# A change to a kernel

A Trainium2 kernel in Tile for eight cores. Each change is traced through the code before it is run; then its result is given, and at the end why.

## The inputs

From the reference program:

~~~python
kernel_name = 'mk_cond_seq_d1_seqx_r2_d9c5c8'
~~~

The reference program's inputs, by name, type and shape, before any split over the cores:

~~~text
x: bfloat16 [2, 2048, 512]
cond_1024: bfloat16 [2, 512]
L0_cond_Wc: bfloat16 [512, 3072]
L0_cond_bc: bfloat16 [3072]
L0_cond_Wq: bfloat16 [512, 512]
L0_cond_bq: bfloat16 [512]
L0_cond_Wk: bfloat16 [512, 512]
L0_cond_bk: bfloat16 [512]
L0_cond_Wv: bfloat16 [512, 512]
L0_cond_bv: bfloat16 [512]
L0_cond_Wo: bfloat16 [512, 512]
L0_cond_bo: bfloat16 [512]
L0_cond_W1: bfloat16 [512, 2048]
L0_cond_b1: bfloat16 [2048]
L0_cond_W2: bfloat16 [2048, 512]
L0_cond_b2: bfloat16 [512]
~~~

## The kernel

This version passes the check below.

~~~python
import contextlib
from concourse import bass, mybir
from concourse.libnrt import (
    TRN2_NUM_CORES_PER_NODE,
    PhysicalAddress,
    get_dma_mask_from_physical,
    logical_to_physical_core_id,
)
from concourse.kernels.custom_comms.operand import DstId, remote_transfer
BF = mybir.dt.bfloat16
F32 = mybir.dt.float32
ALU = mybir.AluOpType
AF = mybir.ActivationFunctionType
ET = mybir.EngineType
NODE = TRN2_NUM_CORES_PER_NODE
GROUPS = [list(range(8))]
S = 2048
H = 512
EPS = 1e-5
QB = 512
NQB = S // QB
NCH = 4
PSUM = bass.MemoryType.PSUM
def input_shard_spec():
    return {}
def _phys(arm, rank):
    node_id_4 = arm.node_id_4
    lg = arm.logical % NODE
    return logical_to_physical_core_id(lg - lg % 8 + rank, node_id_4 & 1, trn_type="TRN2")
def _pick(ps, pd, taken, n):
    free = get_dma_mask_from_physical(ps, pd) & ~taken
    mine = [e for e in range(16) if free >> e & 1][:n]
    assert len(mine) == n, (ps, pd, hex(free))
    return sum(1 << e for e in mine)
def kernel(tc, ins, outs):
    nc = tc.nc
    out = outs[0]
    ins = {k: v[(slice(None),) * len(v.shape)] for k, v in ins.items()}
    x = ins["x"].rearrange("b s f -> (b s) f")
    Wc, bc = ins["L0_cond_Wc"], ins["L0_cond_bc"]
    cond = ins["cond_1024"]
    Wq, Wk, Wv, Wo = (ins["L0_cond_W" + n] for n in "qkvo")
    bq, bk, bv, bo = (ins["L0_cond_b" + n] for n in "qkvo")
    W1, b1, W2, b2 = (ins["L0_cond_" + n] for n in ("W1", "b1", "W2", "b2"))
    pid = nc.sync.partition_id()
    bat = nc.sync.snap(pid // 4)
    grp = nc.sync.snap(pid % 4)
    es = contextlib.ExitStack()
    with es:
        es.enter_context(tc.manual_schedule(engines={ET.PE, ET.Activation, ET.SP, ET.DVE, ET.Pool}))
        cst = es.enter_context(tc.tile_pool(name="cst", bufs=1))
        sm = es.enter_context(tc.tile_pool(name="sm", bufs=6))
        pp = es.enter_context(tc.tile_pool(name="pp", bufs=6))
        yp = es.enter_context(tc.tile_pool(name="yp", bufs=2))
        ps_s = es.enter_context(tc.tile_pool(name="ps_s", bufs=3, space=PSUM))
        ps_a = es.enter_context(tc.tile_pool(name="ps_a", bufs=1, space=PSUM))
        ps_m = es.enter_context(tc.tile_pool(name="ps_m", bufs=1, space=PSUM))
        early = contextlib.ExitStack()
        def T(shape, dt, name):
            return cst.tile(shape, dt, name=name)
        def mm(o, l, r, a, z, **kw):
            nc.tensor.matmul(o, l, r, start=a, stop=z, **kw)
        def bank(shape, dt):
            return ps_m.tile(shape, dt, name="ps")
        kT = [T([128, 512], BF, f"kT{c}") for c in range(NCH)]
        kS = [T([128, 512], BF, f"kS{c}") for c in range(NCH)]
        qT = [T([128, 512], BF, f"qT{c}") for c in range(NCH)]
        qS = [T([128, 512], BF, f"qS{c}") for c in range(NCH)]
        va = [T([128, 4, 4, 33], BF, f"va{c}") for c in range(NCH)]
        xnT = [T([128, 4, 512], BF, f"xnT{c}") for c in range(NCH)]
        wcg = T([128, 4, 4 * H], BF, "wcg")
        wo = T([128, 4, H], BF, "wo")
        w1 = T([128, 4, 2048], BF, "w1")
        w2 = T([128, 16, H], BF, "w2")
        b1T = T([128, 16], BF, "b1T")
        bcT = T([128, 24], BF, "bcT")
        bcast = T([128, 4, H], BF, "bcast")
        xo = T([128, NQB, H], BF, "xo")
        gath = T([128, NQB, 8, H], BF, "gath")
        yall = T([128, NQB, 4, 128], BF, "yall")
        bqkv = T([128, 3], BF, "bqkv")
        wmk = T([128, 4, 128], BF, "wmk")
        wmq = T([128, 4, 128], BF, "wmq")
        wmv = T([128, 4, 128], BF, "wmv")
        cT = T([128, 4], BF, "cT")
        xs = early.enter_context(tc.tile_pool(name="xs", bufs=16))
        ea = early.enter_context(tc.tile_pool(name="ea", bufs=1))
        xw = early.enter_context(tc.tile_pool(name="xw", bufs=4))
        wca = ea.tile([128, 4, 1024], BF, name="wca")
        wqkv = [ea.tile([128, 4, 128], BF, name=f"w{n}") for n in "qkv"]
        Wcv = Wc.rearrange("(k p) n -> p k n", p=128)
        bcv = bc.rearrange("(j p) -> p j", p=128)
        nc.scalar.dma_start(out=wca[:, :, 0:512], in_=Wcv[:, :, 0:512])
        tiny = T([128, 1], F32, "tiny")
        nc.vector.memset(tiny[:], 0.0)
        nc.scalar.activation(tiny[:], tiny[:], AF.Exp)
        xt = {}
        def load_x(t):
            xt[t] = xs.tile([128, H], BF, name="xx")
            nc.sync.dma_start(out=xt[t][:], in_=x[bass.ds(bat * S + t * 128, 128), :])
        def load_w(i, W):
            nc.sync.dma_start(out=wqkv[i][:], in_=W.rearrange("(k p) n -> p k n", p=128)[:, :, bass.ds(grp * 128, 128)])
        load_x(0)
        nc.sync.dma_start(out=cT[:], in_=cond[bass.ds(bat, 1), :].rearrange("o (k p) -> p (o k)", p=128))
        for t in range(1, 4):
            load_x(t)
        nc.sync.dma_start(out=wca[:, :, 512:1024], in_=Wcv[:, :, 512:1024])
        nc.sync.dma_start(out=bcT[:, 0:8], in_=bcv[:, 0:8])
        load_w(1, Wk)
        load_w(0, Wq)
        for i, bb in ((1, bk), (0, bq), (2, bv)):
            nc.sync.dma_start(out=bqkv[:, i:i + 1], in_=bb[bass.ds(grp * 128, 128)].unsqueeze(1))
        load_x(4)
        load_x(5)
        load_w(2, Wv)
        for t in range(6, 16):
            load_x(t)
        ident = T([128, 128], BF, "ident")
        nc.gpsimd.memset(ident[:], 0.0)
        nc.gpsimd.affine_select(out=ident[:], in_=ident[:], compare_op=ALU.not_equal, fill=1.0,
                                base=0, pattern=[[-1, 128]], channel_multiplier=1)
        mhalf = T([128, 4], F32, "mhalf")
        nc.gpsimd.memset(mhalf[:], -0.5)
        for c in range(NCH):
            nc.gpsimd.memset(va[c][:, :, :, 32:33], 1.0)
        warm = T([128, 512], BF, "warm")
        wps = [ps_a.tile([128, 512], F32, name="acc")]
        def warmup(n):
            ps = wps[0]
            for _ in range(n):
                mm(ps[:], warm[:, 0:128], warm[:], True, True)
        c6T = T([128, 24], F32, "c6T")
        def cond_cols(j0, j1, w, wo_):
            ps = bank([128, 512], F32)
            for j in range(j0, j1):
                for k in range(4):
                    mm(ps[:, j - j0:j - j0 + 1], w[:, k, j * 128 - wo_:(j + 1) * 128 - wo_], sT[:, k:k + 1], k == 0, k == 3)
            nc.vector.tensor_add(c6T[:, j0:j1], ps[:, 0:j1 - j0], bcT[:, j0:j1])
        def stats(src, mv):
            st = sm.tile([128, 6], F32, name="st")
            nc.vector.bn_stats(st[:], src)
            nc.vector.bn_aggr(mv, st[:])
        def rstd(mv, rs, n):
            ve = sm.tile([128, 4], F32, name="ve")
            nc.vector.tensor_scalar_add(ve[:, 0:n], mv, EPS)
            nc.gpsimd.tensor_tensor(rs, ve[:, 0:n], mhalf[:, 0:n], op=ALU.pow)
        xnt = {}
        lnp = {}
        def ln_stats(p):
            mv = sm.tile([128, 4, 2], F32, name="mv")
            rs = sm.tile([128, 4], F32, name="rs")
            for i in range(2):
                stats(xt[2 * p + i][:], mv[:, i])
            rstd(mv[:, 0:2, 1], rs[:, 0:2], 2)
            lnp[p] = mv, rs
        def ln_norm(p, e1):
            mv, rs = lnp[p]
            for i, eng in ((0, nc.vector), (1, e1)):
                xnt[2 * p + i] = xw.tile([128, H], BF, name="xn")
                eng.tensor_scalar(xnt[2 * p + i][:], xt[2 * p + i][:], mv[:, i, 0:1], rs[:, i:i + 1],
                                  op0=ALU.subtract, op1=ALU.mult)
        def transposes(pt, t0):
            for i in range(2):
                for k in range(4):
                    nc.tensor.transpose(pt[:, k, i * 128:(i + 1) * 128], xnt[t0 + i][:, k * 128:(k + 1) * 128], ident[:])
        nc.vector.memset(warm[:], 0.0)
        warmup(16)
        mv0 = sm.tile([128, 4, 2], F32, name="mv")
        rs0 = sm.tile([128, 4], F32, name="rs")
        lnp[0] = mv0, rs0
        stats(xt[0][:], mv0[:, 0])
        stats(xt[1][:], mv0[:, 1])
        rstd(mv0[:, 0:2, 1], rs0[:, 0:2], 2)
        ec = T([128, 4], F32, "ec")
        nc.scalar.activation(ec[:], cT[:], AF.Exp, scale=-1.0)
        nc.vector.tensor_scalar_add(ec[:], ec[:], 1.0)
        rc = T([128, 4], F32, "rc")
        nc.vector.reciprocal(rc[:], ec[:])
        sT = T([128, 4], BF, "sT")
        nc.vector.tensor_mul(sT[:], rc[:], cT[:])
        stats(xt[2][:], mv0[:, 2])
        ln_norm(0, nc.vector)
        stats(xt[3][:], mv0[:, 3])
        rstd(mv0[:, 2:4, 1], rs0[:, 2:4], 2)
        lnp[1] = mv0[:, 2:4], rs0[:, 2:4]
        pt0 = ps_s.tile([128, 2, 4, 256], BF, name="sp")
        transposes(pt0[:, 0], 0)
        nc.scalar.activation(xnT[0][:, :, 0:256], pt0[:, 0], AF.Copy)
        warmup(4)
        cond_cols(0, 8, wca, 0)
        sc1 = T([128, 4], F32, "sc1")
        nc.vector.tensor_scalar_add(sc1[:], c6T[:, 4:8], 1.0)
        shb = T([128, 4], BF, "shb")
        nc.vector.tensor_copy(shb[:], c6T[:, 0:4])
        ln_norm(1, nc.vector)
        warmup(2)
        transposes(pt0[:, 1], 2)
        psb = bank([128, 512], F32)
        for i in (1, 0, 2):
            for k in range(4):
                mm(psb[:, i:i + 1], wqkv[i][:, k], shb[:, k:k + 1], k == 0, k == 3)
        cqkv = T([128, 3], F32, "cqkv")
        for k in range(4):
            nc.scalar.activation(wmq[:, k, 0:128], wqkv[0][:, k], AF.Copy, scale=sc1[:, k:k + 1])
        for k in range(4):
            nc.vector.tensor_scalar_mul(wmk[:, k, 0:128], wqkv[1][:, k], sc1[:, k:k + 1])
        nc.vector.tensor_copy(xnT[0][:, :, 256:512], pt0[:, 1])
        nc.vector.tensor_add(cqkv[:], psb[:, 0:3], bqkv[:])
        for k in range(4):
            nc.gpsimd.tensor_scalar_mul(wmv[:, k], wqkv[2][:, k], sc1[:, k:k + 1])
        def proj(ps, w, o, c):
            for k in range(4):
                mm(ps, w[:, k, o:o + 128], xnT[c][:, k], k == 0, k == 3)
        warmup(4)
        pkk = ps_s.tile([128, 2, 512], F32, name="sp")
        pkq = ps_s.tile([128, 2, 512], F32, name="sp")
        proj(pkk[:, 0], wmk, 0, 0)
        proj(pkq[:, 0], wmq, 0, 0)
        ln_stats(2)
        nc.vector.tensor_scalar_add(kT[0][:], pkk[:, 0], cqkv[:, 1:2])
        nc.scalar.activation(qT[0][:], pkq[:, 0], AF.Identity, bias=cqkv[:, 0:1])
        ln_norm(2, nc.vector)
        ln_stats(3)
        act_defer = []
        def v_proj(c):
            ps = bank([128, 4, 128], F32)
            for t in range(4):
                for k in range(4):
                    mm(ps[:, t], xnT[c][:, k, t * 128:(t + 1) * 128], wmv[:, k], k == 0, k == 3)
            def ev():
                nc.scalar.activation(va[c][:, :, :, 0:32], ps[:].rearrange("p t (h d) -> p t h d", h=4), AF.Copy)
            if c == 0:
                nc.vector.tensor_copy(va[c][:, :, :, 0:32], ps[:].rearrange("p t (h d) -> p t h d", h=4))
            else:
                act_defer.append(ev)
        def chunk_T(c, h):
            pt = bank([128, 4, 256], BF)
            transposes(pt, c * 4 + 2 * h)
            nc.vector.tensor_copy(xnT[c][:, :, h * 256:(h + 1) * 256], pt[:])
        def dup(dst, src):
            nc.sync.dma_start(out=dst[64:128, :], in_=src[0:64, :])
            nc.sync.dma_start(out=dst[0:64, :], in_=src[64:128, :])
        def chunk_K(c):
            ps = bank([128, 512], F32)
            proj(ps[:], wmk, 0, c)
            nc.vector.tensor_scalar_add(kT[c][:], ps[:], cqkv[:, 1:2])
            dup(kS[c], kT[c])
            load_gates(c)
        def chunk_Q(c):
            ps = bank([128, 512], F32)
            proj(ps[:], wmq, 0, c)
            nc.vector.tensor_scalar_add(qT[c][:], ps[:], cqkv[:, 0:1])
            dup(qS[c], qT[c])
        seq = [(0, pr, 4 * c + 2 * d, c == 0 and d == 0, d == 1, c) for c in range(4) for pr in range(2) for d in range(2)]
        seq += [(q, pr, 2 * d, d == 0, d == 7, None) for q in range(1, NQB) for pr in range(2) for d in range(8)]
        seq = [(q, pr, kt, kt == 0 or (c is not None and kt % 4 == 0), last, c) for q, pr, kt, _, last, c in seq]
        NIT = len(seq)
        slots = {}
        ptl = {}
        accs = {}
        accS = [T([128, 4, 2, 33], F32, f"accS{p}") for p in range(2)]
        ys = {}
        def qk(j):
            q, pr, kt, _, _, _ = seq[j]
            a = ps_s.tile([128, 2, 512], F32, name="sp")
            b = yield_slot = None
            slots[j] = [a, None]
            return a
        def qk_mm(tile_, q, pr, kt, odd, plain):
            own = (pr == 0) != odd or plain
            if plain:
                base = pr * 64
            else:
                base = 64 if odd else 0
            k_, q_ = (kT, qT) if own else (kS, qS)
            for h in range(2):
                r = base + h * 32
                mm(tile_[:, h], k_[kt // 4][r:r + 32, (kt % 4) * 128:(kt % 4 + 1) * 128], q_[q][r:r + 32, :], True, True,
                   tile_position=(r, 0))
        def emit_qk(j):
            q, pr, kt, _, _, _ = seq[j]
            plain = j < 16 and j % 4 < 2 or j < 4
            a = ps_s.tile([128, 2, 512], F32, name="sp")
            b = ps_s.tile([128, 2, 512], F32, name="sp")
            qk_mm(a, q, pr, kt, False, plain)
            qk_mm(b, q, pr, kt + 1, True, plain)
            slots[j] = [a, b]
        def emit_exp(j, i):
            p = pp.tile([128, 2, 512], BF, name="p")
            nc.scalar.activation(p[:], slots[j][i][:], AF.Exp, scale=1.0 / 32.0)
            ptl[j, i] = p
        def emit_pv(j):
            q, pr, kt0, first, last, c = seq[j]
            if first:
                accs[0] = ps_a.tile([128, 4, 2, 33], F32, name="acc")
            acc = accs[0]
            for i in range(2):
                kt = kt0 + i
                p = ptl.pop((j, i))
                for h in range(2):
                    for s in range(4):
                        mm(acc[:, s, h], p[:, h, s * 128:(s + 1) * 128], va[kt // 4][:, kt % 4, pr * 2 + h],
                           first and i == 0 and h == 0 and s == 0, last and i == 1, skip_group_check=True)
            if not last:
                return
            if q not in ys:
                ys[q] = yp.tile([128, 4, 4, 32], BF, name="y")
            y = ys[q]
            src = acc
            if c is not None:
                if c == 0:
                    nc.vector.tensor_copy(accS[pr][:], acc[:])
                else:
                    nc.vector.tensor_add(accS[pr][:], acc[:], accS[pr][:])
                if c < 3:
                    return
                src = accS[pr]
            rl = sm.tile([128, 4, 2, 1], F32, name="rl")
            nc.vector.reciprocal(rl[:], src[:, :, :, 32:33])
            nc.vector.tensor_mul(y[:, :, pr * 2:pr * 2 + 2], src[:, :, :, 0:32], rl[:].broadcast_to([128, 4, 2, 32]))
        st = {}
        def y_T(q):
            if q == NQB - 1:
                pt = ps_s.tile([128, 2, 8, 128], BF, name="sp")[:, 0, 0:4]
            else:
                pt = bank([128, 4, 128], BF)
            for s in range(4):
                nc.tensor.transpose(pt[:, s], ys[q][:, s].rearrange("p h d -> p (h d)"), ident[:])
            yT = yp.tile([128, 4, 128], BF, name="yT")
            nc.vector.tensor_scalar_add(yT[:], pt[:], cqkv[:, 2:3])
            exchange(q, yT)
        def exchange(q, yT):
            tcc = st["cc"]
            arr = tcc.sems[q]
            for arm in tc.SwitchCoreId([ET.Pool], n=4 * NODE):
                rank = arm.logical % 8
                me = arm.pa.phys
                taken = 0
                trs = []
                for s in range(4):
                    pd = _phys(arm, rank // 4 * 4 + s)
                    m = _pick(me, pd, taken, 4)
                    taken |= m
                    pa = PhysicalAddress.from_phys(pd)
                    trs.append(remote_transfer(dst_ids=[DstId(rid=arm.pa.rid, pnc=pa.pnc)], dma_engine_mask=m,
                                               remote_sem=arr.sem, src=yT[:, s], dst=yall[:, q, rank % 4]))
                tcc.remote_dma_fused(trs)
            tcc.wait_inc(arr, 16, acquire=[yall[:, q]])
        def gather(q, ot):
            tcc = st["cc"]
            arr = tcc.sems[4 + q]
            for arm in tc.SwitchCoreId([ET.Pool], n=4 * NODE):
                rank = arm.logical % 8
                pd = _phys(arm, 0)
                m = _pick(arm.pa.phys, pd, 0, 8)
                pa = PhysicalAddress.from_phys(pd)
                tcc.remote_dma_fused([remote_transfer(dst_ids=[DstId(rid=arm.pa.rid, pnc=pa.pnc)], dma_engine_mask=m,
                                                      remote_sem=arr.sem, src=ot[:], dst=gath[:, q, rank])])
                if rank == 0 and q == NQB - 1:
                    tcc.wait_inc(arr, 64, acquire=[gath[:, q]])
            if q == NQB - 1:
                store(q)
        def gather_wait(q):
            for arm in tc.SwitchCoreId([ET.Pool], n=4 * NODE):
                if arm.logical % 8 == 0:
                    st["cc"].wait_inc(st["cc"].sems[4 + q], 64, acquire=[gath[:, q]])
            store(q)
        def store(q):
            for b in range(2):
                nc.sync.dma_start(out=out[b, q * QB:(q + 1) * QB, :].rearrange("(s p) f -> p s f", p=128),
                                  in_=gath[:, q, b * 4:b * 4 + 4])
        def mlp(q):
            d = {}
            wk = st["wk"]
            def wo_mm(i):
                if i == 0:
                    d["wops"] = bank([128, 512], F32)
                ps = d["wops"]
                for g in range(2 * i, 2 * i + 2):
                    mm(ps[:], yall[:, q, g], wo[:, g], g == 0, g == 3)
                if i == 0:
                    return
                x1 = d["x1"] = wk.tile([128, H], F32, name="x1")
                nc.vector.tensor_add(x1[:], ps[:], xo[:, q])
                mv = sm.tile([128, 4, 2], F32, name="mv")
                rs = sm.tile([128, 4], F32, name="rs")
                stats(x1[:], mv[:, 0])
                rstd(mv[:, 0:1, 1], rs[:, 0:1], 1)
                d["mv"] = mv, rs
            def norm2():
                x1, (mv, rs) = d["x1"], d["mv"]
                xn = d["xn"] = wk.tile([128, H], BF, name="xn2")
                nc.vector.tensor_scalar(xn[:], x1[:], mv[:, 0, 0:1], rs[:, 0:1], op0=ALU.subtract, op1=ALU.mult)
                nc.vector.tensor_add(x1[:], x1[:], gbias[:, 1])
            def tr():
                xn = d["xn"]
                pt = bank([128, 4, 128], BF)
                for k in range(4):
                    nc.tensor.transpose(pt[:, k], xn[:, k * 128:(k + 1) * 128], ident[:])
                xm = d["xm"] = wk.tile([128, 4, 128], BF, name="xm")
                for k in range(4):
                    nc.vector.tensor_scalar(xm[:, k], pt[:, k], st["sc2"][:, k:k + 1], c6T[:, 12 + k:13 + k],
                                            op0=ALU.mult, op1=ALU.add)
                d["hb"] = wk.tile([128, 16, 128], F32, name="hb")
            def w1_mm(i, ph=None):
                m4 = i // 2
                if i % 2 == 0:
                    d["ph"] = bank([128, 4, 128], F32) if ph is None else ph.rearrange("p (m t) -> p m t", m=4)
                ph = d["ph"]
                for mmi in range(2 * (i % 2), 2 * (i % 2) + 2):
                    m = m4 * 4 + mmi
                    for k in range(4):
                        mm(ph[:, mmi], w1[:, k, m * 128:(m + 1) * 128], d["xm"][:, k], k == 0, k == 3)
                if i % 2 == 0:
                    return
                nc.vector.tensor_tensor(d["hb"][:, m4 * 4:m4 * 4 + 4], ph[:],
                                        b1T[:, m4 * 4:m4 * 4 + 4].unsqueeze(2).broadcast_to([128, 4, 128]), op=ALU.add)
            def gelu(a, z):
                if "hT" not in d:
                    d["hT"] = wk.tile([128, 16, 128], BF, name="hT")
                nc.scalar.activation(d["hT"][:, a:z], d["hb"][:, a:z], AF.Gelu)
            def w2_mm(i, n):
                if i == 0:
                    d["po"] = bank([128, 512], F32)
                for m in range(16 * i // n, 16 * (i + 1) // n):
                    mm(d["po"][:], d["hT"][:, m], w2[:, m], m == 0, m == 15)
                if i == n - 1:
                    ot = wk.tile([128, H], BF, name="ot")
                    nc.vector.tensor_add(ot[:], d["po"][:], d["x1"][:])
                    gather(q, ot)
            return wo_mm, tr, w1_mm, gelu, w2_mm, norm2
        wl = {}
        W1v = W1.rearrange("(k p) n -> p k n", p=128)
        W2v = W2.rearrange("(k p) n -> p k n", p=128)
        def load_gates(i):
            if i == 0:
                nc.sync.dma_start(out=wcg[:, :, 0:1024], in_=Wcv[:, :, 1024:2048])
            elif i == 1:
                nc.sync.dma_start(out=wcg[:, :, 1024:2048], in_=Wcv[:, :, 2048:3072])
                nc.sync.dma_start(out=bcT[:, 8:24], in_=bcv[:, 8:24])
                for i_, src in enumerate((bc[1024:1536], bc[2560:3072], bo, b2)):
                    nc.sync.dma_start(out=bcast[:, i_], in_=src.unsqueeze(0).broadcast_to([128, H]))
            elif i == 2:
                nc.sync.dma_start(out=wo[:], in_=Wo.rearrange("(k p) n -> p k n", p=128))
                nc.sync.dma_start(out=w1[:, :, 0:1024], in_=W1v[:, :, 0:1024])
            else:
                for q in range(NQB):
                    nc.sync.dma_start(out=xo[:, q], in_=x[bass.ds(bat * S + q * QB + grp * 128, 128), :])
                nc.sync.dma_start(out=b1T[:], in_=b1.rearrange("(j p) -> p j", p=128))
                nc.sync.dma_start(out=w1[:, :, 1024:2048], in_=W1v[:, :, 1024:2048])
                for a in range(2):
                    nc.sync.dma_start(out=w2[:, a * 8:a * 8 + 8], in_=W2v[:, a * 8:a * 8 + 8])
        gb = T([128, 2, H], BF, "gb")
        gbias = T([128, 2, H], BF, "gbias")
        sTb = T([128, 4, 128], BF, "sTb")
        nc.gpsimd.tensor_copy(sTb[:], sT[:].unsqueeze(2).broadcast_to([128, 4, 128]))
        def cond2():
            cond_cols(12, 20, wcg, 1024)
            sc2 = st["sc2"] = T([128, 4], F32, "sc2")
            nc.vector.tensor_scalar_add(sc2[:], c6T[:, 16:20], 1.0)
        def gate(i):
            c0 = (0, 1536)[i]
            ps = bank([128, 512], F32)
            for k in range(4):
                mm(ps[:], sTb[:, k], wcg[:, k, c0:c0 + H], k == 0, k == 3)
            nc.vector.tensor_add(gb[:, i], ps[:], bcast[:, i])
            nc.vector.tensor_mul(gbias[:, i], gb[:, i], bcast[:, 2 + i])
            if i == 0:
                for k in range(4):
                    nc.vector.tensor_mul(wo[:, k], wo[:, k], gb[:, 0])
                for q in range(NQB):
                    nc.vector.tensor_add(xo[:, q], xo[:, q], gbias[:, 0])
            else:
                pass
        def scale_w2(a):
            for k in range(4 * a, 4 * a + 4):
                nc.vector.tensor_mul(w2[:, k], w2[:, k], gb[:, 1])
        forced = {}
        def at(it, fn, *a):
            forced.setdefault(it, []).append((fn, a))
        at(0, chunk_T, 1, 0)
        at(1, chunk_T, 1, 1)
        for c in range(1, NCH):
            at(4 * c - 2, chunk_K, c)
            at(4 * c - 1, v_proj, c)
            if c < 3:
                at(4 * c, chunk_T, c + 1, 0)
                at(4 * c + 1, chunk_T, c + 1, 1)
        pend = []
        def bg(start, gap, cost, fn, *a):
            pend.append((start, gap, cost, fn, a))
        at(12, chunk_Q, 1)
        at(13, gate, 0)
        at(14, cond2)
        at(15, gate, 1)
        at(16, chunk_Q, 2)
        at(17, y_T, 0)
        at(18, chunk_Q, 3)
        for a in range(4):
            bg(19, 1, 0.0, scale_w2, a)
        def open_late():
            early.close()
            st["wk"] = es.enter_context(tc.tile_pool(name="wk", bufs=2))
            st["cc"] = es.enter_context(tc.collective(replica_groups=GROUPS, shared_outs=[yall[:], gath[:]], sems=2 * NQB))
        ms = {}
        def add_mlp(q, start):
            def first():
                ms[q] = mlp(q)
                ms[q][0](0)
            bg(start, 1, 0.53, first)
            bg(0, 1, 0.53, lambda: ms[q][0](1))
            bg(0, 1, 0.0, lambda: ms[q][5]())
            bg(0, 1, 0.3, lambda: ms[q][1]())
            for m4 in range(8):
                bg(0, 2 if m4 == 0 else 0, 0.53, lambda m4=m4: ms[q][2](m4))
            if True:
                bg(0, 1, 0.0, lambda: ms[q][3](0, 16))
                for i in range(8):
                    bg(0, 2 if i == 0 else 0, 0.53, lambda i=i: ms[q][4](i, 8))
        add_mlp(0, 21)
        bg(33, 1, 0.3, y_T, 1)
        add_mlp(1, 37)
        bg(49, 1, 0.3, y_T, 2)
        bg(0, 1, 0, gather_wait, 0)
        add_mlp(2, 53)
        at(60, gather_wait, 1)
        emit_qk(0)
        dup(kS[0], kT[0])
        dup(qS[0], qT[0])
        load_gates(0)
        v_proj(0)
        after = {0: [(ln_norm, 3)], 1: [(ln_stats, 4)], 2: [(ln_norm, 4), (ln_stats, 5)], 3: [(ln_norm, 5)],
                 4: [(ln_stats, 6)], 5: [(ln_norm, 6), (ln_stats, 7)], 6: [(ln_norm, 7)]}
        def dummy():
            ps = bank([128, 512], F32)
            mm(ps[:], warm[:, 0:128], warm[:], True, True)
            mm(ps[:], warm[:, 0:128], warm[:], True, True)
        def zero_gath(i):
            nc.gpsimd.memset(gath[:, i // 8, i % 8], 0.0)
        last_it = -10
        spent = 0.0
        for j in range(NIT + 1):
            if j < NIT:
                emit_exp(j, 0)
            while act_defer:
                act_defer.pop()()
            if j + 1 < NIT:
                emit_qk(j + 1)
            if j < NIT:
                emit_exp(j, 1)
            if j >= 1:
                emit_pv(j - 1)
            for fn, a in forced.get(j, ()):
                fn(*a)
            for fn, p in after.get(j, ()):
                if fn is ln_norm:
                    fn(p, nc.gpsimd if p > 3 else nc.vector)
                else:
                    fn(p)
            if 8 <= j < 16:
                for i in range(4 * (j - 8), 4 * (j - 8) + 4):
                    zero_gath(i)
            if j == 15:
                open_late()
            spent = max(spent - 0.85, -0.2)
            work = 0.0
            while pend and j >= pend[0][0] and j - last_it >= pend[0][1] and spent < 0.35:
                _, _, cost, fn, a = pend.pop(0)
                fn(*a)
                last_it = j
                spent += cost
                work += cost
            if j not in forced and work < 0.3 and j < NIT:
                dummy()
        y_T(3)
        for _, _, _, fn, a in pend:
            fn(*a)
        wps[0] = ps_a.tile([128, 512], F32, name="acc")
        warmup(6)
        wo_mm, tr, w1_mm, gelu, w2_mm, norm2 = mlp(3)
        wo_mm(0)
        wo_mm(1)
        norm2()
        gather_wait(2)
        warmup(10)
        tr()
        warmup(2)
        for m4 in range(4):
            ph = ps_s.tile([128, 2, 512], F32, name="sp")[:, 0]
            w1_mm(2 * m4, ph)
            w1_mm(2 * m4 + 1)
        for m4 in range(4):
            gelu(m4 * 4, m4 * 4 + 4)
        w2_mm(0, 1)
~~~

## The check

Each version is built for the chip and then run in the instruction-level simulator with its race detector on. The run must end, and the outputs must be finite and agree with the reference within bounds. A version can fail by a data race, a semaphore race, a deadlock, NaN or inf, wrong values, a read of memory that it has not written, or a refusal by the build. The simulator fills memory that was never written with NaN and refuses most reads of bytes that still belong to an earlier tile. Tile gives a tile its slot at its first write; tiles of one tag take their slots in the order in which the code first writes them, while other ready work may be reordered; a deadlock over slots is found when the kernel is built.

## Change 1, to the kernel above

~~~diff
--- before.py
+++ after.py
@@ -376,6 +376,7 @@
                 if i == 0:
                     d["wops"] = bank([128, 512], F32)
                 ps = d["wops"]
+                st["open"] = i == 0
                 for g in range(2 * i, 2 * i + 2):
                     mm(ps[:], yall[:, q, g], wo[:, g], g == 0, g == 3)
                 if i == 0:
@@ -407,6 +408,7 @@
                 if i % 2 == 0:
                     d["ph"] = bank([128, 4, 128], F32) if ph is None else ph.rearrange("p (m t) -> p m t", m=4)
                 ph = d["ph"]
+                st["open"] = i % 2 == 0
                 for mmi in range(2 * (i % 2), 2 * (i % 2) + 2):
                     m = m4 * 4 + mmi
                     for k in range(4):
@@ -422,6 +424,7 @@
             def w2_mm(i, n):
                 if i == 0:
                     d["po"] = bank([128, 512], F32)
+                st["open"] = i < n - 1
                 for m in range(16 * i // n, 16 * (i + 1) // n):
                     mm(d["po"][:], d["hT"][:, m], w2[:, m], m == 0, m == 15)
                 if i == n - 1:
@@ -448,8 +451,9 @@
                     nc.sync.dma_start(out=xo[:, q], in_=x[bass.ds(bat * S + q * QB + grp * 128, 128), :])
                 nc.sync.dma_start(out=b1T[:], in_=b1.rearrange("(j p) -> p j", p=128))
                 nc.sync.dma_start(out=w1[:, :, 1024:2048], in_=W1v[:, :, 1024:2048])
-                for a in range(2):
-                    nc.sync.dma_start(out=w2[:, a * 8:a * 8 + 8], in_=W2v[:, a * 8:a * 8 + 8])
+        def load_w2():
+            for a in range(2):
+                nc.sync.dma_start(out=w2[:, a * 8:a * 8 + 8], in_=W2v[:, a * 8:a * 8 + 8])
         gb = T([128, 2, H], BF, "gb")
         gbias = T([128, 2, H], BF, "gbias")
         sTb = T([128, 4, 128], BF, "sTb")
@@ -490,6 +494,7 @@
         def bg(start, gap, cost, fn, *a):
             pend.append((start, gap, cost, fn, a))
         at(12, chunk_Q, 1)
+        at(12, load_w2)
         at(13, gate, 0)
         at(14, cond2)
         at(15, gate, 1)
@@ -497,7 +502,7 @@
         at(17, y_T, 0)
         at(18, chunk_Q, 3)
         for a in range(4):
-            bg(19, 1, 0.0, scale_w2, a)
+            bg(19, 1 - a % 2, 0.0, scale_w2, a)
         def open_late():
             early.close()
             st["wk"] = es.enter_context(tc.tile_pool(name="wk", bufs=2))
@@ -508,22 +513,24 @@
                 ms[q] = mlp(q)
                 ms[q][0](0)
             bg(start, 1, 0.53, first)
-            bg(0, 1, 0.53, lambda: ms[q][0](1))
+            bg(0, 0, 0.53, lambda: ms[q][0](1))
             bg(0, 1, 0.0, lambda: ms[q][5]())
             bg(0, 1, 0.3, lambda: ms[q][1]())
             for m4 in range(8):
-                bg(0, 2 if m4 == 0 else 0, 0.53, lambda m4=m4: ms[q][2](m4))
-            if True:
-                bg(0, 1, 0.0, lambda: ms[q][3](0, 16))
-                for i in range(8):
-                    bg(0, 2 if i == 0 else 0, 0.53, lambda i=i: ms[q][4](i, 8))
+                bg(0, 1 if m4 == 0 else 0, 0.53, lambda m4=m4: ms[q][2](m4))
+            def last():
+                ms[q][3](0, 8)
+                ms[q][3](8, 16)
+                for i in range(6):
+                    ms[q][4](i, 8)
+            bg(0, 1, 1.0, last)
+            for i in range(6, 8):
+                bg(0, 1 if i == 6 else 0, 0.53, lambda i=i: ms[q][4](i, 8))
         add_mlp(0, 21)
-        bg(33, 1, 0.3, y_T, 1)
         add_mlp(1, 37)
-        bg(49, 1, 0.3, y_T, 2)
-        bg(0, 1, 0, gather_wait, 0)
+        at(36, gather_wait, 0)
+        at(52, gather_wait, 1)
         add_mlp(2, 53)
-        at(60, gather_wait, 1)
         emit_qk(0)
         dup(kS[0], kT[0])
         dup(qS[0], qT[0])
@@ -531,6 +538,12 @@
         v_proj(0)
         after = {0: [(ln_norm, 3)], 1: [(ln_stats, 4)], 2: [(ln_norm, 4), (ln_stats, 5)], 3: [(ln_norm, 5)],
                  4: [(ln_stats, 6)], 5: [(ln_norm, 6), (ln_stats, 7)], 6: [(ln_norm, 7)]}
+        ylist = [(33, 1), (49, 2)]
+        def try_y(j):
+            if ylist and j >= ylist[0][0] and not st.get("open"):
+                y_T(ylist.pop(0)[1])
+                return 0.3
+            return 0.0
         def dummy():
             ps = bank([128, 512], F32)
             mm(ps[:], warm[:, 0:128], warm[:], True, True)
@@ -562,15 +575,19 @@
                     zero_gath(i)
             if j == 15:
                 open_late()
-            spent = max(spent - 0.85, -0.2)
-            work = 0.0
+            spent = max(spent - 0.9, -0.2)
+            work = try_y(j)
+            spent += work
             while pend and j >= pend[0][0] and j - last_it >= pend[0][1] and spent < 0.35:
                 _, _, cost, fn, a = pend.pop(0)
                 fn(*a)
                 last_it = j
                 spent += cost
                 work += cost
-            if j not in forced and work < 0.3 and j < NIT:
+                y_ = try_y(j)
+                work += y_
+                spent += y_
+            if j not in forced and work < 0.3 and j < NIT and not st.get("open"):
                 dummy()
         y_T(3)
         for _, _, _, fn, a in pend:
~~~

### Trace

1. Hunks in order.
 - `wo_mm`, `w1_mm`, `w2_mm` each set `st["open"]`: a Python flag, no memory.
 - The two `w2` loads leave `load_gates(3)` and become `load_w2`, forced at 12 (SP queue, buffer `w2`).
 - The `scale_w2` gaps become 1, 0, 1, 0.
 - In `add_mlp`, the second `wo_mm` gets gap 0, the first `w1_mm` gap 1, and `last` bundles two gelus (`hb`, `hT`) with `w2_mm` 0 to 5 (the `ps_m` slot).
 - `y_T` 1 and 2 leave `pend` for `ylist`/`try_y` (`ps_m` slot, `yT`, `sems[1]`, `sems[2]`).
 - `gather_wait` 0 and 1 are forced at 36 and 52 (`sems[4]`, `sems[5]`, `gath`).
 - The budget decay is 0.9 and the dummy is gated on `open`.

2. New names. `st = {}` stands before `mlp`, and `try_y` uses `st.get`, so the absent key is safe before the first MLP. `load_w2` closes over `W2v`, which is assigned above it; `at` stores `load_w2` with an empty tuple, and the loop calls `fn(*a)`. `last` uses `ms[q][3]` and `ms[q][4]`, and the returned tuple `wo_mm, tr, w1_mm, gelu, w2_mm, norm2` makes those gelu and w2_mm. `q` is the parameter of `add_mlp`, so no late binding reaches another q.

3. Is `w2` written before it is scaled and used? `load_w2` runs at j=12, after `chunk_Q(1)`. Its two DMAs cover m 0..7 and 8..15, all 16 blocks. `scale_w2` starts at 19: a=0,1 at j=19 and a=2,3 at j=20, each taking four blocks. `gate` 1 writes `gb[:, 1]` at 15. The first `w2_mm` comes much later. The DMA needs a wait from DVE, and Tile draws it from the access history. `w2` is in `cst`, so closing `early` at 15 does not touch it. Every byte has its writer earlier in the code.

4. The budget, run by hand. Before 21 `spent` sits at -0.2.
 - j=21: `first` brings 0.33, below 0.35; the next has gap 0, so `wo_mm(1)` runs too, 0.86.
 - j=22: -0.04, `norm2`; `tr` has gap 1.
 - j=23: -0.2, `tr`, 0.1.
 - j=24: w1 0 and 1, 0.86. j=25: w1 2, 0.49. j=26: w1 3 and 4. j=27: w1 5. j=28: w1 6 and 7, 0.86.
 - j=29: -0.04, `last`, 0.96.
 - j=30: 0.06, w2 6, 0.59.
 - j=31: -0.2, w2 7 and `gather(0)`, 0.33.
 
 The next entry starts at 37. MLP 1 repeats this from 37 to 47, MLP 2 from 53 to 63, inside the loop's last j=64.

5. Can another `bank()` tile come between two halves of an open group? `ps_m` has `bufs=1`, all tiles of one name, so an intruder would wait for a release that depends on later PE work, a cycle. Open states end j=25 (w1 2), j=26 (w1 4), j=27 closed, j=29 (w2 5), j=30 (w2 6). At these j the work is at least 0.53, and `not st.get("open")` stops the dummy as well. `try_y` tests the same flag. Forced entries past 18 are only the two `gather_wait` calls, which take no bank. The flag is cleared at the odd `w1_mm`, at `wo_mm(1)` and at `i == n - 1`, and the evacuating DVE instruction follows inside the same function before `try_y` is called. For w2 the `tensor_add` from `d["po"]` also precedes the return. The slot question has no cycle left.

6. Does y_T keep its place before its consumer? `emit_pv(31)` finishes `ys[1]` at j=32. At j=33 `open` is False, so `y_T(1)` runs and `exchange(1)` waits for 16. `first` for MLP 1 reads `yall[:, 1]` at 37. `emit_pv(47)` runs at 48, `y_T(2)` at 49, MLP 2 at 53. The `y` slots (`bufs=2`): y for q=2 is first written at j=40, after `y_T(0)` at 17; y for q=3 at j=56, after `y_T(1)` at 33. Both old tiles have had their last reader by then. `yT` for q=2 follows the sends of `yT` 0, which Tile tracks as readers.

7. Does a wait on Pool now come ahead of its own increments? Rank 0's wait for 64 is met by 8 senders of 8 engines, its own included. `gather(0)` is at 31, the wait at 36; `gather(1)` at 47, the wait at 52. Pool order on every core is gather 0, exchange 1, wait 0, gather 1, exchange 2, wait 1, gather 2. Across cores, `gather(0)` needs only exchange 0, whose sends all cores issue at 17. Rank 0 blocked at wait 0 holds nothing that a peer's `gather(0)` needs. At wait 1, `gather(1)` needs exchange 1 of each batch, issued at 33 before any wait of 36. No cross-core cycle forms.

8. Could different increments meet these waits? Each exchange uses `tcc.sems[q]` and each gather `tcc.sems[4 + q]`, eight in all as `sems=2 * NQB`. `store(0)` reads `gath[:, 0]` after the acquire, while remote writes of q=1 go to `gath[:, 1]`. The Trainium skill says only the full DMA count means that data landed; 64 is the full count here. The zeroing of `gath` is at 8 to 15, ahead of the opening of the collective. The implementation of the collective is not printed, but the regions and counts are unchanged.

9. Split gelu and the bundle. `gelu(0, 8)` and `gelu(8, 16)` write disjoint halves of one `hT`; `hb` is complete after w1 7. `w2_mm` 0 to 5 read m 0..11, behind both gelus through Tile's waits. On ACT these gelus follow `emit_exp(29, 1)`, whose scores were issued at j=28; on PE `emit_qk(30)` and `emit_pv(28)` precede the w2 matmuls. Every dependency points back in the code. The operands are bf16 and fp32 SBUF, as for the single gelu.

10. Accumulation. The start flags of the wo, w1 and w2 groups are untouched: for w2, `m == 0` starts and `m == 15` stops. The Trainium skill's PSUM page says that a `first_mm` in the same bank clears the written bits of an open group; step 5 shows that no other matmul enters the `ps_m` bank while one is open, and two live tiles do not share a bank. Sums therefore stay whole.

11. Tail. MLP 2 ends at 63, so `pend` is empty; `y_T(3)` takes a `ps_s` slot, and `gather_wait(2)` follows `gather(2)`. `ylist` is empty by 49. The tail ignores `open`.

12. Weighing. No fault was found. The riskiest new access is the earlier `gather_wait(0)` at 36, closed by `gather(q, ot)` inside `w2_mm` at j=31. Next is the free-floating `y_T` on the one-slot bank, closed by `not st.get("open")`. What remains uncertain is the unprinted collective code. The forecast is a pass.

Verdict before the run: it passes the check (chance of passing: 90 in 100).

### Result

The version passed the check.

## Why change 1 passed

A near version deadlocked:

~~~text
concourse.bass_interp.DeadlockException: Deadlock detected!
Tile ps_2362 (needed by I-2363, InstMatmult from kernel.py::328) is waiting for a slot of tag 'ps' (without tag= or offset=, a tile's tag is its name) of pool 'ps_m' (bufs=1); all of that tag's slots are held by ps_2291.
If the tiles on a line above must be live at the same time, raise bufs= for their tag or give some of them another tag.
Core 0, ins I-2364, InstMatmult from kernel.py::328 deadlocked waiting for instruction I-2363, InstMatmult from kernel.py::328 to start in instruction I-2364
[cut]
~~~

From that version to this one (the hunks that bear on the fault; 3 others are left out):

~~~diff
--- before.py
+++ after.py
@@ -423,4 +425,5 @@
                 if i == 0:
                     d["po"] = bank([128, 512], F32)
+                st["open"] = i < n - 1
                 for m in range(16 * i // n, 16 * (i + 1) // n):
                     mm(d["po"][:], d["hT"][:, m], w2[:, m], m == 0, m == 15)
@@ -500,5 +503,5 @@
         at(18, chunk_Q, 3)
         for a in range(4):
-            bg(19, 1, 0.0, scale_w2, a)
+            bg(19, 1 - a % 2, 0.0, scale_w2, a)
         def open_late():
             early.close()
@@ -525,8 +528,6 @@
                 bg(0, 1 if i == 6 else 0, 0.53, lambda i=i: ms[q][4](i, 8))
         add_mlp(0, 21)
-        at(33, y_T, 1)
         add_mlp(1, 37)
         at(36, gather_wait, 0)
-        at(49, y_T, 2)
         at(52, gather_wait, 1)
         add_mlp(2, 53)
@@ -538,4 +539,10 @@
         after = {0: [(ln_norm, 3)], 1: [(ln_stats, 4)], 2: [(ln_norm, 4), (ln_stats, 5)], 3: [(ln_norm, 5)],
                  4: [(ln_stats, 6)], 5: [(ln_norm, 6), (ln_stats, 7)], 6: [(ln_norm, 7)]}
+        ylist = [(33, 1), (49, 2)]
+        def try_y(j):
+            if ylist and j >= ylist[0][0] and not st.get("open"):
+                y_T(ylist.pop(0)[1])
+                return 0.3
+            return 0.0
         def dummy():
             ps = bank([128, 512], F32)
@@ -569,6 +576,7 @@
             if j == 15:
                 open_late()
-            spent = max(spent - 0.85, -0.2)
-            work = 0.0
+            spent = max(spent - 0.9, -0.2)
+            work = try_y(j)
+            spent += work
             while pend and j >= pend[0][0] and j - last_it >= pend[0][1] and spent < 0.35:
                 _, _, cost, fn, a = pend.pop(0)
~~~

The easiest place to break is the single slot of `ps_m`. A w2 sum keeps its `bank` tile over several trips, and a `y_T` written between two of its `w2_mm` parts needs that slot. The slot frees only after the later parts, which stand behind `y_T` in the code. The message states the rule: tag 'ps', bufs=1, slot held.

Counted back from the hunk headers, kernel.py::328 is the transpose in `y_T`. The holder ps_2291 is likely `d["po"]`; the message does not name it.

In the near version the four `scale_w2` take trips 19 to 22, so MLP 0 starts at 23. `last` runs at 31 with w2 parts 0 to 5, and part 6 at 32. At 33 the forced `at(33, y_T, 1)` runs before the `pend` loop, with part 7 missing.

Here `bg(19, 1 - a % 2, 0.0, scale_w2, a)` ends at 20. MLP 0 starts at 21 and part 7 runs at 31, so the bank is closed at 33. `if ylist and j >= ylist[0][0] and not st.get("open"):` guards the same place whatever the pace. On this schedule it holds nothing back, because at 33 and 49 the flag is already False.

On a chip. No chip run of this version is shown, and a pass in the simulator leaves that open.

The trace in hindsight. Step 5, with the counts of step 4, decided it: no other `ps` tile enters while a group is open. The recount agrees with step 4 (`last` at 29, part 6 at 30, part 7 at 31).

Step 7 is false in "Rank 0 blocked at wait 0" and in placing "wait 0" and "wait 1" in the Pool order. By default `wait_inc` executes nothing and holds no engine; later accesses to the acquired `gath[:, q]`, here those of `store`, wait. Its conclusion of no cycle stands. For the same reason step 6 is false in "`exchange(1)` waits for 16": the call only declares the count, and the reads of `yall[:, 1]` in MLP 1 wait for it.

Step 12 therefore ranks the moved `gather_wait(0)` above the `y_T` on the one-slot bank, which the near run shows to be the sharper risk.

Steps 8 and 12 left the collective code open as unprinted; the result settles it for the simulator only.

To carry over. When work is re-paced or forced at fixed trips around a sum held across trips in a one-slot pool, replay the scheduler's budget by hand and check that every other user of that tag falls outside the open span.
